# A change to a kernel

A Trainium2 kernel in raw Bass. Each change is traced through the code before it is run; then its result is given, and at the end why.

## The kernel

This version passes the check below. Parts that the changes do not touch are left out, as marked.

~~~python
from contextlib import ExitStack
import numpy as np
import concourse.bass as bass
from concourse import mybir
ALU = mybir.AluOpType
ACT = mybir.ActivationFunctionType
F32 = mybir.dt.float32
F32R = mybir.dt.float32r
BF16 = mybir.dt.bfloat16
U32 = mybir.dt.uint32
I32 = mybir.dt.int32
AX = mybir.AxisListType
P = 128
BATCH, SEQ = 16, 256
PAIR = 2
TOK = PAIR * SEQ
TILES = TOK // P
PASSES = BATCH // PAIR
HEADS, HD = 16, 8
GROUPS, QUAD = 4, 32
HPG = HEADS // GROUPS
V1 = HD + 1
V2 = 2 * V1
EXPERTS = 8
# ... lines 25 to 27 left out
MQH, MQD = 4, 32
MV1 = MQD + 1
BANKS = 4
# ... lines 31 to 38 left out
STAGES = {
# ... lines 40 to 53 left out
    "causal2": [("g", 1)] + HEADED,
    "mlp": [("g", 1), ("router", EXPERTS), ("up", FF0), ("down", FF0)],
    "arccos": [("q", P), ("k", P), ("v", P), ("o", P), ("bq", 1), ("bk", 1), ("bv", P), ("bo", 1)],
# ... lines 57 to 62 stand in the diff
        first, names = at, {}
        for name, width in parts:
            names[name] = (at, width)
# ... lines 66 to 68 left out
class Turn:
    def __init__(self, register, shift):
        self.register, self.shift = register, shift
    def count(self, per_pass, more):
        fixed = self.shift * per_pass + more
        return fixed if self.register is None else self.register * per_pass + fixed
class Signal:
    def __init__(self, sem, counts, ahead=0):
        self.sem, self.base, self.total, self.ahead = sem, {}, 0, ahead
        for stage in sorted(counts, key=ORDER.index):
            self.base[stage] = self.total
            self.total += counts[stage]
    def at(self, turn, stage, n=1):
        return turn.count(self.total, self.ahead + self.base[stage] + n)
    def before(self, turn):
        return turn.count(self.total, self.ahead)
ORDER = ["load", "causal0", "moe0", "causal1", "mqa", "moe1", "linear", "causal2", "mlp",
         "arccos", "qlora", "block0_in", "block0", "block1_in", "block1", "block2_in", "block2"]
CAUSAL = ("causal0", "causal1", "causal2")
# ... lines 88 to 106 stand in the diff
RESID = ["load", "causal0", "moe0", "causal1", "mqa", "moe1", "linear", "causal2", "mlp", "arccos",
         "block0_in", "block0", "block1_in", "block1", "block2_in", "block2"]
MROUNDS = PAIR * 3
MSETS = MROUNDS * 2
ESETS = PAIR * HPG
TRIOS = (3, 3, 2)
CSETS = GROUPS * len(TRIOS)
HEADW = SEQ + P
QSETS = PAIR * 2
UNITS = PAIR * 2
# ... lines 117 to 146 stand in the diff
    for half in halves:
        for _ in half:
            pass
# ... lines 150 to 206 stand in the diff
        self.part_hi = scratch[:, 6 * TOK:7 * TOK]
        self.parts = {s: [parts[:, j * TOK:(j + 1) * TOK] for j in range(HPG)] for s in HEADED_STAGES}
        self.parts["arccos"] = [] if self.front else [self.y[:], self.z[:], self.sq[:], self.cen[:]]
# ... lines 210 to 216 left out
        self.gate = scratch[:, 5 * TOK:7 * TOK].rearrange("p (s t) -> p s t", s=2)
        self.lg, self.pr, self.t8, self.wtok = (sb(n, [P, TILES, EXPERTS]) for n in ("lg", "pr", "t8", "wtok"))
# ... lines 219 to 225 stand in the diff
        self.resid = signal("resid", {r: 1 for r in RESID}, ahead=1)
        self.norm_mean = signal("norm_mean", {n: 1 for n in centred})
# ... lines 228 to 238 left out
        self.q_ready = signal("q_ready", {s: 2 for s in HEADED_STAGES + ("arccos",)} | {"mqa": 1})
        self.k_ready = signal("k_ready", {s: 2 for s in HEADED_STAGES + ("arccos",)} | {"mqa": 1})
# ... lines 241 to 246 stand in the diff
        self.negm_ready = signal("negm_ready", {s: 1 for s in CAUSAL + ("mqa",)})
        self.score_ps = signal("score_ps", {s: CSETS for s in CAUSAL} | {"linear": 2 * ESETS, "mqa": QSETS, "arccos": 2 * UNITS})
# ... lines 249 to 295 left out
        return self.z if stage in ("mqa", "causal2") else self.x
def build(nc, x_dram, w_dram, qw_dram, out_dram):
    cols, width = columns()
    with ExitStack() as ctx:
        def sb(name, shape, dt=F32):
            return ctx.enter_context(nc.sbuf_tensor(name, shape, dt))
        def sem(name):
# ... lines 303 to 336 stand in the diff
            src, _, centred, _, _, gain = NORMS[n]
            yield
            if centred:
                yield
                pe.wait_ge(*source(h, turn, n))
                nc.tensor.matmul(h.ps[:, centre_bank(n), :], C("centre"), h.buf[src][:], start=True, stop=True)\
                    .then_inc(h.norm_mean.sem, 1)
# ... lines 344 to 350 stand in the diff
            src, _, centred, eps, _, _ = NORMS[n]
            yield
# ... lines 353 to 356 left out
            else:
                yield
                act.wait_ge(*source(h, turn, n))
                nc.scalar.activation(h.sq[:], h.buf[src][:], ACT.Square).then_inc(h.norm_sq.sem, 1)
# ... lines 361 to 364 left out
            if n in TWICE:
                nc.scalar.activation(h.cen[:], h.ps[:, 1, :], ACT.Ln, scale=RMS_SCALE, bias=C("eps56")).then_inc(h.norm_ln.sem, 1)
                nc.scalar.activation(h.sq[:], h.ps[:, 1, :], ACT.Ln, bias=C(eps)).then_inc(h.norm_ln.sem, 1)
# ... lines 368 to 370 left out
            else:
                nc.scalar.activation(h.sq[:], h.ps[:, 1, :], ACT.Ln, bias=C(eps)).then_inc(h.norm_ln.sem, 1)
# ... lines 373 to 375 left out
        def norm_dve(dve, h, turn, n):
            src, dst, centred, _, _, gain = NORMS[n]
            yield
# ... lines 379 to 389 stand in the diff
                centred_x = h.ps[:, centre_bank(n), :]
                nc.vector.scalar_tensor_tensor(out=h.buf[dst][:], in0=centred_x, scalar=W(gain, "g"), in1=h.cen[:],
# ... lines 392 to 395 left out
            elif centred:
                nc.vector.tensor_tensor(h.buf[dst][:], h.ps[:, centre_bank(n), :], h.sq[:], ALU.mult).then_inc(h.norm_out.sem, 1)
# ... lines 398 to 403 stand in the diff
            for t in range(TILES):
                last = nc.tensor.matmul(h.ps[:, bank, t * n:(t + 1) * n], h.xn[:, t * P:(t + 1) * P], w,
                                        start=True, stop=True)
# ... lines 407 to 413 stand in the diff
                    pe.wait_ge(h.norm_out.sem, h.norm_out.at(turn, s, 2))
                last = nc.tensor.matmul(h.ps[:, g, :], W(s, "q")[:, g * P:(g + 1) * P], h.xn[:], start=True, stop=True)
# ... lines 416 to 428 left out
        def high_act(act, ps, high, sign, done):
            nc.scalar.activation(high.bitcast(F32R), ps, ACT.Copy, scale=C(sign)).then_inc(done.sem, 1)
# ... lines 431 to 433 left out
        def headed_project_act(act, h, turn, s):
            for i, (ps_sig, sign, high) in enumerate(((h.q_ps, "q_sign", h.q_high), (h.k_ps, "k_sign", h.k_high))):
                yield
                for c in range(2):
                    two = slice(2 * c, 2 * c + 2)
                    yield
                    act.wait_ge(ps_sig.sem, ps_sig.at(turn, s, c + 1))
                    if s == "linear":
                        nc.scalar.activation(h.rect[:, two, :], h.ps[:, two, :], ACT.Relu).then_inc(h.rect_ready.sem, 1)
# ... lines 443 to 450 left out
            nc.scalar.activation(h.v18[:].rearrange("p t h (c d) -> p (t h) c d", c=2)[:, :, :, 0:HD],
                                 values.unsqueeze(2).broadcast_to([P, TILES * HEADS, 2, HD]), ACT.Copy).then_inc(h.v_ready.sem, 1)
# ... lines 453 to 458 left out
        def split_queries_dve(dve, h, turn, s, src):
            for c in range(2):
                two = slice(2 * c, 2 * c + 2)
# ... lines 462 to 464 left out
        def split_keys_dve(dve, h, turn, s, src):
            for c in range(2):
                two = slice(2 * c, 2 * c + 2)
# ... lines 468 to 470 left out
        def mset(m):
            b, part, js = m // 6, m // 2 % 3, slice(2 * (m % 2), 2 * (m % 2) + 2)
# ... lines 473 to 507 left out
        def max_dve(dve, h, turn, s):
            for m in range(MSETS):
# ... lines 510 to 515 stand in the diff
                                        AX.X, ALU.max, negate=True).then_inc(h.max_done.sem, 1)
            yield from max_end_dve(dve, h, turn, s, MSETS)
# ... lines 518 to 526 left out
        def trio(e):
            g, i = e // len(TRIOS), e % len(TRIOS)
            first = sum(TRIOS[:i])
# ... lines 530 to 606 left out
        def linear_pv_pe(pe, h, turn, s, e):
# ... lines 608 to 616 left out
            for g in range(GROUPS):
                hd = HPG * g + j
                out = h.ps[rows(g, V2), 3, b * SEQ:(b + 1) * SEQ]
                first, second = h.v18[:, 2 * b, hd, :], h.v18[:, 2 * b + 1, hd, :]
# ... lines 621 to 676 left out
        def heads_out_pe(pe, h, turn, s):
            yield
            pe.wait_ge(h.part_ready.sem, h.part_ready.at(turn, s, UNITS if s == "arccos" else HPG))
# ... lines 680 to 686 stand in the diff
                last.then_inc(done.sem, 1)
            yield
            pe.wait_ge(h.yT_ready.sem, h.yT_ready.at(turn, s))
            nc.tensor.matmul(h.ps[:, 1, :], W(s, "o"), h.xn[:], start=True, stop=True).then_inc(h.o_ps.sem, 1)
        def heads_out_act(act, h, turn, s):
# ... lines 692 to 696 left out
            if s == "linear":
                nc.scalar.activation(recip, h.ps[:, 1, :], ACT.Ln, bias=C("lin_eps")).then_inc(h.den_ln.sem, 1)
# ... lines 699 to 703 left out
        def heads_out_dve(dve, h, turn, s):
# ... lines 705 to 707 left out
            nc.vector.tensor_tensor(h.xn[:], h.ps[:, 0, :], h.recip[s], ALU.mult).then_inc(h.yT_ready.sem, 1)
            yield from residual_dve(dve, h, turn, s)
        def residual_dve(dve, h, turn, s):
# ... lines 711 to 713 left out
            if s == "arccos":
                nc.vector.scalar_tensor_tensor(out=r[:], in0=h.ps[:, 1, :], scalar=W(s, "bo"), in1=r[:],
                                               op0=ALU.add, op1=ALU.add).then_inc(h.resid.sem, 1)
            else:
                nc.vector.tensor_tensor(r[:], r[:], h.ps[:, 1, :], ALU.add).then_inc(h.resid.sem, 1)
# ... lines 719 to 761 left out
        def mqa_out_pe(pe, h, turn, s):
# ... lines 763 to 769 left out
            nc.tensor.matmul(h.ps[:, 1, :], W(s, "o"), h.xn[:], start=True, stop=True).then_inc(h.o_ps.sem, 1)
        def mqa_out_act(act, h, turn, s):
            yield
            act.wait_ge(h.yT_ps.sem, h.yT_ps.at(turn, s))
# ... lines 774 to 780 stand in the diff
            values_pe(h, 2, W(s, "v"), MQD)
            for m in range(TILES):
# ... lines 783 to 857 left out
        def mqa_dve(dve, h, turn, s):
# ... lines 859 to 871 left out
                yield
                yield from mqa_norm_dve(dve, h, turn, s, b)
# ... lines 874 to 880 stand in the diff
            values_pe(h, 2, W(s, "v"), P)
            yield
            for i, (bank, square) in enumerate(((3, h.sq), (0, h.cen))):
                yield
                pe.wait_ge(h.arc_sq.sem, h.arc_sq.at(turn, s, i + 1))
                nc.tensor.matmul(h.ps[:, bank, :], C("blk8"), square[:], start=True, stop=True).then_inc(h.arc_norm_ps.sem, 1)
# ... lines 887 to 938 left out
        def arccos_act(act, h, turn, s):
# ... lines 940 to 956 left out
            for i, (sign, high) in enumerate((("q_sign", h.q_high), ("k_sign", h.k_high))):
                yield
                for c in range(2):
                    two = slice(2 * c, 2 * c + 2)
# ... lines 961 to 965 left out
            for u in range(UNITS):
                cosines = h.cosines[:, u % 2, :]
# ... lines 968 to 980 left out
        def arccos_sums_dve(dve, h, turn, s, u):
            yield
            dve.wait_ge(h.arc_pass.sem, h.arc_pass.at(turn, s, ARC_STEPS * (u + 1)))
            for kt in range(2):
                nc.vector.tensor_reduce(
                    h.nsum[:, kt, :].rearrange("p (g2 j) -> p j g2", g2=2),
                    h.cosines[:, u % 2, kt * 4 * TOK:(kt + 1) * 4 * TOK].rearrange("p (j g2 q) -> p j g2 q", g2=2, q=SEQ),
                    AX.X, ALU.add).then_inc(h.nsum_step.sem, 1)
# ... lines 989 to 999 left out
        def arccos_dve(dve, h, turn, s):
            yield
            dve.wait_ge(h.v_ps.sem, h.v_ps.at(turn, s))
            nc.vector.tensor_tensor(h.v9[:, :, :, 0:HD].rearrange("p t h d -> p (t h) d"),
                                    h.ps[:, 2, :].rearrange("p (h d) -> p h d", d=HD),
                                    W(s, "bv").unsqueeze(1).broadcast_to([P, TILES, P])
                                    .rearrange("p t (h d) -> p t h d", d=HD), ALU.add).then_inc(h.v_ready.sem, 1)
# ... lines 1007 to 1039 left out
                if 0 < u <= UNITS:
                    yield
            yield from heads_out_dve(dve, h, turn, s)
# ... lines 1043 to 1049 stand in the diff
            last.then_inc(h.logits_ps.sem, 1)
            if s == "moe0":
                yield
# ... lines 1053 to 1075 left out
        def router_act(act, h, turn, s):
# ... lines 1077 to 1091 left out
            else:
                yield
                act.wait_ge(h.wbc_ps.sem, h.wbc_ps.at(turn, s))
                nc.scalar.activation(h.wbc[:, 0:BANKS, :], h.ps[:], ACT.Copy).then_inc(h.wbc_ready.sem, 1)
        def router_dve(dve, h, turn, s):
            n = 0
            def step(ins, then_max=False):
# ... lines 1099 to 1102 left out
                if then_max:
                    dve.sem_inc(wait_carrier)
# ... lines 1105 to 1126 left out
            first, second = t8[:, :, 0:1], t8[:, :, 1:2]
# ... lines 1128 to 1166 left out
        def moe0_pe(pe, h, turn, s):
            yield from router_pe(pe, h, turn, s)
            w1, w2 = W(s, "w1"), W(s, "w2")
            for f in range(FSETS + 1):
# ... lines 1171 to 1181 left out
                if f > 0:
                    e, part = (f - 1) // 2, (f - 1) % 2
# ... lines 1184 to 1204 left out
        def moe0_dve(dve, h, turn, s):
            yield from router_dve(dve, h, turn, s)
            for e in range(EXPERTS):
# ... lines 1208 to 1214 left out
                nc.vector.scalar_tensor_tensor(out=h.tmp, in0=h.ps[:, 2 + e % 2, :], scalar=W(s, "b2")[:, e:e + 1],
                                               in1=h.wbc[:, e, :], op0=ALU.add, op1=ALU.mult).then_inc(h.ffn_taken.sem, 1)
# ... lines 1217 to 1219 left out
                nc.vector.tensor_tensor(h.x[:], h.x[:], h.tmp, ALU.add).then_inc(done.sem, 1)
# ... lines 1221 to 1249 left out
        def moe1_dve(dve, h, turn, s):
            yield from router_dve(dve, h, turn, s)
            for e in range(EXPERTS + 2):
# ... lines 1253 to 1262 left out
                if e > 0:
# ... lines 1264 to 1273 left out
                    yield
                    dve.wait_ge(h.ffn_taken.sem, h.ffn_taken.at(turn, s, f + 1))
# ... lines 1276 to 1283 stand in the diff
                yield
                if f > 0:
# ... lines 1286 to 1308 left out
        def mlp_dve(dve, h, turn, s):
# ... lines 1310 to 1316 left out
            nc.vector.tensor_tensor(h.z[:], h.z[:], h.tmp, ALU.add).then_inc(h.ffn_added.sem, 1)
            yield
            dve.wait_ge(h.ffn_added.sem, h.ffn_added.at(turn, s))
            nc.vector.tensor_tensor(h.x[:], h.x[:], h.z[:], ALU.add).then_inc(h.resid.sem, 1)
        def block_pe(pe, h, turn, s):
            i = int(s[-1])
            yield
            if i == 0:
                yield
                pe.wait_ge(h.norm_out.sem, h.norm_out.at(turn, "qlora"))
            else:
                pe.wait_ge(h.resid.sem, h.resid.at(turn, f"block{i - 1}"))
# ... lines 1329 to 1335 left out
        def block_act(act, h, turn, s):
# ... lines 1337 to 1342 left out
            nc.scalar.activation(h.sq[:], h.xn[:], ACT.Gelu, scale=W("qlora", "gamma")[:, i:i + 1],
                                 bias=W("qlora", "beta")[:, i:i + 1]).then_inc(h.gelu_ready.sem, 1)
        def block_dve(dve, h, turn, s):
# ... lines 1346 to 1349 left out
            nc.vector.tensor_scalar(h.y[:], h.ps[:, 2, :], bias[:, 2 * i:2 * i + 1], None, ALU.add).then_inc(h.resid.sem, 1)
# ... lines 1351 to 1354 left out
            nc.vector.scalar_tensor_tensor(out=out[:], in0=h.ps[:, 3, :], scalar=bias[:, 2 * i + 1:2 * i + 2],
                                           in1=h.z[:], op0=ALU.add, op1=ALU.add).then_inc(done.sem, 1)
            if i == 2:
                yield
                dve.wait_ge(h.lin_sum.sem, h.lin_sum.at(turn, s))
                nc.vector.tensor_tensor(h.z[:], h.x[:], h.y[:], ALU.add).then_inc(h.resid.sem, 1)
# ... lines 1361 to 1364 left out
            in_table[0] = name
        def run(eng, runs, stage_of, before_back=None):
# ... lines 1367 to 1431 stand in the diff
            pe.wait_ge(consts_ready, CONSTS)
            run(pe, PE_RUNS, {"norm": norm_pe, "causal": headed_pe, "linear": headed_pe, "mqa": mqa_pe, "moe0": moe0_pe,
                     "moe1": moe1_pe, "mlp": mlp_pe, "arccos": arccos_pe, "block": block_pe}, lora_pe)
        @block.scalar
        def _(act):
            act.wait_ge(loaded["const"], 16)
            act.wait_ge(consts_ready, CONSTS)
            run(act, ACT_RUNS, {"norm": norm_act, "causal": headed_act, "linear": headed_act, "mqa": mqa_act, "moe0": moe0_act,
# ... lines 1440 to 1446 stand in the diff
            dve.wait_ge(loaded["lora"], 16)
# ... lines 1448 to 1454 stand in the diff
            dve.wait_ge(loaded["const"], 16)
            dve.wait_ge(loaded["masks"], 16)
            nc.vector.tensor_copy(ident_bf[:], C("ident")).then_inc(consts_ready, 1)
            nc.vector.tensor_copy(mask_q[:], W("masks", "mask_q")).then_inc(consts_ready, 1)
            nc.vector.tensor_copy(before_bf[:], W("masks", "before")).then_inc(consts_ready, 1)
            nc.vector.tensor_copy(max_rows[:], C("max_rows")).then_inc(consts_ready, 1)
# ... lines 1461 to 1468 stand in the diff
    p = np.arange(P)
    head, dim = p // HD, p % HD
# ... lines 1471 to 1473 left out
    den = np.zeros((P, HPG, P), np.float32)
    for first in (0, V1):
        den[QUAD * (head // HPG) + first + HD, head % HPG, p] = 1.0
    dense = np.zeros((P, HPG, P), np.float32)
    for first in (0, V1):
# ... lines 1479 to 1487 left out
    return {"ident": np.eye(P, dtype=np.float32), "blk8": (head[:, None] == head[None, :]).astype(np.float32),
# ... lines 1489 to 1494 left out
            "iota": np.tile(np.arange(EXPERTS, dtype=np.float32), (P, 1)), "eps5": col(1e-5), "eps6": col(1e-6), "eps56": col(1e-11),
            "half": col(0.5), "one": col(1.0), "ln1024": col(np.log(1024.0)), "lin_eps": col(LIN_EPS), "den": den.reshape(P, -1), "dense": dense.reshape(P, -1)}
def _quadrants(w, rows_first):
    heads = w.reshape(P, HPG, GROUPS, HD).transpose(0, 2, 1, 3) if rows_first else w.reshape(P, GROUPS, HPG, HD)
    return np.tile(heads[:, :, :, None, :], (1, 1, 1, QUAD // HD, 1)).reshape(P, GROUPS * P)
# ... lines 1500 to 1506 left out
def kernel(**inputs):
# ... lines 1508 to 1516 left out
    both = {n: np.concatenate([a[f"L1_ffn_e{n}"], a[f"L1_ffn_s{n}"][None]], 0) for n in ("W1", "W2", "W3")}
    parts = {
# ... lines 1519 to 1524 left out
        "mqa": {"g": a["L1_ffn_g1"][:, None], "q": a["L1_ffn_Wq"].T, "k": np.tile(a["L1_ffn_Wkc"].T, (1, MQH)),
# ... lines 1526 to 1545 left out
    args.append(nc.dram_tensor("out_dram", (P, BATCH * SEQ), F32, kind="ExternalOutput").ap())
# ... lines 1547 to 1550 left out
~~~

## The check

Each version is built for the chip and then run in the instruction-level simulator with its race detector on. The run must end, and the outputs must be finite and agree with the reference within bounds. A version can fail by a data race, a semaphore race, a deadlock, NaN or inf, wrong values, a read of memory that it has not written, or a refusal by the build. The simulator fills memory that was never written with NaN and refuses most reads of bytes that still belong to an earlier tile.

## Change 1, to the kernel above

~~~diff
--- before.py
+++ after.py
@@ -57,6 +57,8 @@
     "qlora": [("bias", 6), ("gamma", 3), ("beta", 3)],
 }
 ONCE = ("masks", "lora")
+LOADS = {"const": ("const",), "masks": ("masks",), "first": ("causal0",), "moe0": ("moe0",), "front": ("causal1", "mqa", "moe1"),
+         "lora": ("lora",), "back": ("qlora", "linear"), "late": ("causal2", "mlp", "arccos")}
 def columns():
     out, at = {}, 0
     for stage, parts in STAGES.items():
@@ -88,19 +90,19 @@
 HEADED_STAGES = ("causal0", "causal1", "linear", "causal2")
 ATTENTION = HEADED_STAGES + ("mqa", "arccos")
 NORMS = {
-    "causal0": ("x", "xn", True, "eps5", ("resid", "load"), None),
-    "moe0": ("x", "xn", True, "eps5", ("resid", "causal0"), None),
-    "causal1": ("x", "xn", True, "eps5", ("resid", "moe0"), None),
-    "mqa": ("x", "xn", True, "eps5", ("resid", "causal1"), "mqa"),
-    "moe1": ("z", "xn", False, "eps6", ("resid", "mqa"), "moe1"),
-    "linear": ("x", "xn", True, "eps5", ("handed", "moe1"), None),
-    "causal2": ("x", "xn", True, "eps5", ("resid", "linear"), "causal2"),
-    "mlp": ("z", "xn", False, "eps6", ("resid", "causal2"), "mlp"),
-    "arccos": ("x", "xn", True, "eps5", ("resid", "mlp"), None),
-    "qlora": ("x", "z", True, "eps5", ("resid", "arccos"), None),
-    "block0": ("y", "xn", True, "eps5", ("resid", "block0_in"), None),
-    "block1": ("y", "xn", True, "eps5", ("resid", "block1_in"), None),
-    "block2": ("y", "xn", True, "eps5", ("resid", "block2_in"), None),
+    "causal0": ("x", "xn", True, "eps5", "load", None),
+    "moe0": ("x", "xn", True, "eps5", "causal0", None),
+    "causal1": ("x", "xn", True, "eps5", "moe0", None),
+    "mqa": ("x", "xn", True, "eps5", "causal1", "mqa"),
+    "moe1": ("z", "xn", False, "eps6", "mqa", "moe1"),
+    "linear": ("x", "xn", True, "eps5", "load", None),
+    "causal2": ("x", "xn", True, "eps5", "linear", "causal2"),
+    "mlp": ("z", "xn", False, "eps6", "causal2", "mlp"),
+    "arccos": ("x", "xn", True, "eps5", "mlp", None),
+    "qlora": ("x", "z", True, "eps5", "arccos", None),
+    "block0": ("y", "xn", True, "eps5", "block0_in", None),
+    "block1": ("y", "xn", True, "eps5", "block1_in", None),
+    "block2": ("y", "xn", True, "eps5", "block2_in", None),
 }
 TWICE = ("mqa", "causal2")
 RMS_SCALE = 1.0 + 1e-6
@@ -117,30 +119,19 @@
 UHEADS = HEADS // 2
 ARC_STEPS = 6
 FSETS = EXPERTS * 2
-PE_RUNS = (
-    1, 2, 1, 1, 1, 2, 2, 2, 2, 1, 2, 2, 2, 10, 1, 8, 1, 8, 1, 3, 3, 1, 2, 2, 2, 3, 2, 2, 1, 1, 1, 1, 1, 2, 2, 2,
-    1, 1, 1, 1, 1, 1, 1, 1, 1, 1, 1, 2, 2, 2, 1, 3, 2, 1, 2, 2, 1, 2, 1, 2, 1, 2, 1, 2, 2, 2, 1, 2, 1, 2, 2, 2,
-    1, 1, 1, 4, 1, 2, 2, 3, 1, 1, 2, 2, 2, 3, 1, 4, 1, 1, 1, 1, 2, 3, 1, 1, 2, 1, 1, 1, 2, 2, 1, 2, 2, 2, 1, 14,
-    3, 1, 2, 1, 2, 2, 1, 1, 1, 2, 2, 2, 1, 1, 1, 1, 4, 1, 2, 2, 2, 1, 1, 1, 5, 3, 2, 1, 1, 1, 4, 1, 70,
-)
-ACT_RUNS = (
-    1, 3, 2, 3, 3, 5, 3, 4, 2, 1, 1, 22, 2, 3, 2, 1, 2, 2, 14, 2, 2, 2, 2, 2, 1, 2, 2, 5, 2, 5, 2, 2, 3, 5, 2,
-    2, 3, 2, 1, 7, 2, 4, 7, 5, 4, 3, 4, 2, 4, 3, 4, 7, 5, 3, 3, 3, 4, 3, 12, 28, 15, 3, 2, 2, 3, 3, 4, 2, 1, 3,
-    1, 9, 2, 2, 2, 3, 2, 1, 72,
-)
-DVE_RUNS = (
-    1, 1, 1, 2, 2, 3, 3, 2, 3, 1, 4, 4, 2, 3, 2, 4, 4, 1, 4, 1, 4, 3, 4, 3, 2, 12, 2, 18, 2, 2, 2, 4, 4, 2, 3,
-    1, 2, 1, 1, 3, 2, 3, 2, 4, 2, 4, 2, 7, 2, 3, 1, 1, 1, 1, 1, 2, 1, 26, 2, 2, 3, 2, 2, 1, 1, 2, 5, 1, 4, 1, 4,
-    2, 10, 1, 5, 1, 1, 2, 2, 3, 74,
-)
+REGION = 62784
+PE_RUNS = {"fronts": (), "both": (0, 9999), "backs": ()}
+ACT_RUNS = {"fronts": (), "both": (0, 9999), "backs": ()}
+DVE_RUNS = {"fronts": (), "both": (0, 9999), "backs": ()}
 FRONT = [("norm", "causal0"), ("causal", "causal0"), ("norm", "moe0"), ("moe0", "moe0"), ("norm", "causal1"),
          ("causal", "causal1"), ("norm", "mqa"), ("mqa", "mqa"), ("norm", "moe1"), ("moe1", "moe1")]
 BACK = [("norm", "linear"), ("linear", "linear"), ("norm", "causal2"), ("causal", "causal2"),
         ("norm", "mlp"), ("mlp", "mlp"), ("norm", "arccos"), ("arccos", "arccos"), ("norm", "qlora"),
         ("block", "block0"), ("block", "block1"), ("block", "block2")]
 def weave(runs, halves):
-    for half in halves:
-        next(half)
+    if runs:
+        for half in halves:
+            next(half)
     for i, steps in enumerate(runs):
         for _ in range(steps):
             next(halves[i % 2], None)
@@ -150,57 +141,71 @@
 def in_turn(parts, turn, stage_of):
     for kind, name in parts:
         yield from stage_of[kind](turn, name)
+class Region:
+    def __init__(self, nc, ctx, name, size):
+        self.nc, self.ctx, self.name, self.size = nc, ctx, name, size
+        ctx.enter_context(nc.sbuf_tensor(f"{name}_region", [P, size // 4], F32))
+        self.base = nc.sbuf_base - size
+        self.v18 = ctx.enter_context(nc.sbuf_tensor(f"{name}_v18", [P, TILES, HEADS, V2], F32))
+        self.ps = ctx.enter_context(nc.psum_tensor(f"{name}_ps", [P, BANKS, 512], F32))
+        self.sems, self.spent = {}, {}
+    def sem(self, sig):
+        if sig not in self.sems:
+            self.sems[sig] = self.ctx.enter_context(self.nc.semaphore(f"{self.name}_{sig}"))
+        return self.sems[sig]
 class Half:
-    def __init__(self, nc, ctx, name, parts):
-        stages = {n for _, n in parts} | {f"block{i}_in" for i in range(3)} | {"load"}
-        self.front = parts is FRONT
+    def __init__(self, region, name, parts, passes):
+        nc = region.nc
+        stages = {n for _, n in parts} | {"load"}
+        self.front, self.region, self.passes = parts is FRONT, region, passes
         if not self.front:
-            stages -= {"load"}
-        else:
-            stages -= {f"block{i}_in" for i in range(3)}
+            stages |= {f"block{i}_in" for i in range(3)}
         norms = [n for kind, n in parts if kind == "norm"] + [n for kind, n in parts if kind == "block"]
-        def sb(buf, shape, dt=F32):
-            return ctx.enter_context(nc.sbuf_tensor(f"{name}_{buf}", shape, dt))
+        def sb(buf, shape, dt=F32, size=4):
+            out = nc.alloc_sbuf_tensor_at(f"{name}_{buf}", shape, dt, offset=region.base + used[0])
+            used[1] = used[0]
+            used[0] += -(-size * int(np.prod(shape[1:])) // 32) * 32
+            assert used[0] <= region.size, (name, buf, used[0])
+            return out
         def rounded(buf, shape, first=0):
-            return nc.alloc_sbuf_tensor_at(f"{name}_{buf}", shape, F32R, offset=last_at[0] + 4 * first)
-        def at_last(buf, shape):
-            out = sb(buf, shape)
-            last_at[0] = nc.sbuf_base - 4 * int(np.prod(shape[1:]))
-            return out
-        last_at = [0]
+            return nc.alloc_sbuf_tensor_at(f"{name}_{buf}", shape, F32R, offset=region.base + used[1] + 4 * first)
+        used = [0, 0]
         def signal(sig, counts, ahead=0):
             mine = {s: n for s, n in counts.items() if s in stages}
-            return Signal(ctx.enter_context(nc.semaphore(f"{name}_{sig}")), mine, ahead) if mine else None
-        self.ps = ctx.enter_context(nc.psum_tensor(f"{name}_ps", [P, BANKS, 512], F32))
+            if not mine:
+                return None
+            out = Signal(region.sem(sig), mine, region.spent.get(sig, ahead))
+            region.spent[sig] = out.ahead + passes * out.total
+            return out
+        self.ps = region.ps
         self.x = sb("x", [P, TOK])
         self.z = sb("z", [P, TOK])
         self.xn = sb("xn", [P, TOK])
         self.cen = sb("cen", [P, TOK])
         self.sq = sb("sq", [P, TOK])
-        self.qk = at_last("qk", [P, 2 * GROUPS, TOK])
+        self.qk = sb("qk", [P, 2 * GROUPS, TOK])
         qkr = rounded("qkr", [P, 2 * GROUPS, TOK])
         self.q4, self.k4 = self.qk[:, 0:GROUPS, :], self.qk[:, GROUPS:, :]
         self.q4r, self.k4r = qkr[:, 0:GROUPS, :], qkr[:, GROUPS:, :]
         self.wbc = self.qk
-        self.v18 = sb("v18", [P, TILES, HEADS, V2])
+        self.v18 = region.v18
         self.v9 = self.v18[:, :, :, 0:V1]
         if self.front:
             self.rden = sb("rden", [P, PAIR, 2 * MQH])
             self.v33 = sb("v33", [P, TILES, MV1])
             self.xin = sb("xin", [P, TOK])
             scratch = sb("scratch", [P, 7 * TOK])
-            parts = at_last("parts", [P, HPG * TOK])
+            parts = sb("parts", [P, HPG * TOK])
             self.split_parts = rounded("split_parts", [P, HPG * TOK])
             self.negm, self.maxTr = sb("negm", [P, TILES, P]), sb("maxTr", [P, TOK], F32R)
             self.ytok = scratch[:, 6 * TOK:7 * TOK].rearrange("p (t c) -> p t c", t=TILES)
         else:
             self.vs = sb("vs", [P, 2, UHEADS, V1])
             self.nsum = sb("nsum", [P, 2, UHEADS])
-            scratch = at_last("cosines", [P, 2 * 2 * UHEADS * SEQ])
+            scratch = sb("cosines", [P, 2 * 2 * UHEADS * SEQ])
             self.cosines = scratch[:, :].rearrange("p (u c) -> p u c", u=2)
             self.maxTr = rounded("maxTr", [P, TOK], 13 * TOK)
             self.split_parts = rounded("split_parts", [P, HPG * TOK], 8 * TOK)
-            self.scratch = scratch
             parts = scratch[:, 8 * TOK:12 * TOK]
             self.negm = scratch[:, 12 * TOK:13 * TOK].rearrange("p (t c) -> p t c", t=TILES)
             self.y = sb("y", [P, TOK])
@@ -219,7 +224,7 @@
         if self.front:
             self.ixf, self.oh1, self.oh2, self.ohs = (sb(n, [P, TILES, EXPERTS]) for n in ("ixf", "oh1", "oh2", "ohs"))
             self.ix = sb("ix", [P, TILES, EXPERTS], U32)
-            self.ohs_bf = sb("ohs_bf", [P, TILES, EXPERTS], BF16)
+            self.ohs_bf = sb("ohs_bf", [P, TILES, EXPERTS], BF16, 2)
         self.s1, self.s2, self.s3, self.s4 = (sb(n, [P, TILES, 1]) for n in ("s1", "s2", "s3", "s4"))
         self.buf = {"x": self.x, "z": self.z, "xn": self.xn, "y": None if self.front else self.y}
         centred = [n for n in norms if NORMS[n][2]]
@@ -241,6 +246,7 @@
         self.v_ready = signal("v_ready", {s: 1 for s in ATTENTION})
         self.max_ps = signal("max_ps", {s: MSETS for s in CAUSAL} | {"mqa": 2 * TILES})
         self.max_done = signal("max_done", {s: MSETS for s in CAUSAL} | {"mqa": 2 * TILES})
+        self.negm_clear = signal("negm_clear", {"causal2": 1})
         self.max_pair = signal("max_pair", {s: 1 for s in CAUSAL + ("mqa",)})
         self.negm_high = signal("negm_high", {s: 1 for s in CAUSAL + ("mqa",)})
         self.negm_ps = signal("negm_ps", {s: 1 for s in CAUSAL + ("mqa",)})
@@ -303,34 +309,47 @@
             return ctx.enter_context(nc.semaphore(name))
         skip = cols["const"][0]
         wts = sb("wts", [P, width - skip])
+        wts_base = nc.sbuf_base - 4 * (width - skip)
+        picks = {}
+        for n in ("den", "dense"):
+            first = cols["const"][2][n][0] - skip
+            picks[n] = nc.alloc_sbuf_tensor_at(f"picks_{n}", [P, HPG * P], F32R, offset=wts_base + 4 * first)
         weff = sb("weff", [P, 6 * P])
+        weff_int = nc.alloc_sbuf_tensor_at("weff_int", [P, 6 * P], I32, offset=nc.sbuf_base - 4 * 6 * P)
         ident_bf, mask_q, before_bf, ones_bf = (
             sb(n, [P, P], BF16) for n in ("ident_bf", "mask_q", "before_bf", "ones_bf"))
-        zero_bf = sb("zero_bf", [P, 1], BF16)
+        zero_bf, spare = sb("zero_bf", [P, 1], BF16), sb("spare", [P, 1])
         max_rows = sb("max_rows", [P, GROUPS], F32R)
-        picks = {n: sb(f"picks_{n}", [P, HPG * P], F32R) for n in ("den", "dense")}
-        front, back = Half(nc, ctx, "front", FRONT), Half(nc, ctx, "back", BACK)
-        once = back.scratch[:, 0:skip]
-        qint = back.scratch[:, skip:skip + 6 * P].bitcast(I32)
+        handed = [sb(f"handed{i}", [P, TOK]) for i in range(2)]
+        one, two = Region(nc, ctx, "one", REGION), Region(nc, ctx, "two", REGION)
+        one_front, two_front = Half(one, "front", FRONT, PASSES - 1), Half(two, "front2", FRONT, 1)
+        two_back, one_back = Half(two, "back", BACK, PASSES - 1), Half(one, "back2", BACK, 1)
+        def once_at(s):
+            first = cols["arccos" if s == "masks" else "causal2"][0] - skip
+            return wts[:, first:first + cols[s][1] - cols[s][0]]
         def W(stage, name):
             at, n = cols[stage][2][name]
-            return once[:, at:at + n] if stage in ONCE else wts[:, at - skip:at - skip + n]
+            if stage in ONCE:
+                return once_at(stage)[:, at - cols[stage][0]:at - cols[stage][0] + n]
+            return wts[:, at - skip:at - skip + n]
         def C(name):
             return W("const", name)
-        loaded = {s: sem(f"loaded_{s}") for s in STAGES}
+        loaded = {g: sem(f"loaded_{g}") for g in LOADS}
+        group = {s: g for g, stages in LOADS.items() for s in stages}
         qint_loaded = sem("qint_loaded")
         consts_ready = sem("consts_ready")
         wait_carrier = sem("wait_carrier")
         dequant_step = sem("dequant_step")
         lora_ps = sem("lora_ps")
         weff_ready = sem("weff_ready")
-        xin_loaded = sem("xin_loaded")
+        xin_loaded = {one_front: sem("xin_loaded"), two_front: sem("xin2_loaded")}
+        moved = sem("moved")
         out_stored = sem("out_stored")
+        def weights_of(s):
+            return loaded[group[s]], 16 * len(LOADS[group[s]])
         block = ctx.enter_context(nc.Block())
         def source(h, turn, n):
-            kind, after = NORMS[n][4]
-            sig = {"resid": h.resid, "handed": front.resid}[kind]
-            return sig.sem, sig.at(turn, after)
+            return h.resid.sem, h.resid.at(turn, NORMS[n][4])
         def centre_bank(n):
             return 3 if n in TWICE else 0
         def norm_pe(pe, h, turn, n):
@@ -344,7 +363,7 @@
             yield
             if gain:
                 yield
-                pe.wait_ge(loaded[gain], 16)
+                pe.wait_ge(*weights_of(gain))
             pe.wait_ge(h.norm_sq.sem, h.norm_sq.at(turn, n))
             nc.tensor.matmul(h.ps[:, 1, :], C("mean"), h.sq[:], start=True, stop=True).then_inc(h.norm_var.sem, 1)
         def norm_act(act, h, turn, n):
@@ -379,11 +398,13 @@
             if n == "causal0":
                 yield
                 dve.wait_ge(h.resid.sem, h.resid.before(turn))
-                dve.wait_ge(xin_loaded, turn.count(16, 16))
+                dve.wait_ge(xin_loaded[h], turn.count(16, 16))
                 nc.vector.tensor_copy(h.x[:], h.xin[:]).then_inc(h.resid.sem, 1)
-            if n == "causal2":
+            if n == "causal2" and h is two_back:
                 yield
                 dve.wait_ge(out_stored, turn.count(16, 16))
+            if n == "linear":
+                yield from take_over_dve(dve, h, turn)
             yield
             dve.wait_ge(h.norm_rstd.sem, h.norm_rstd.at(turn, n))
             if n in TWICE:
@@ -398,6 +419,21 @@
             else:
                 nc.vector.scalar_tensor_tensor(out=h.buf[dst][:], in0=h.buf[src][:], scalar=W(gain, "g"), in1=h.sq[:],
                                                op0=ALU.mult, op1=ALU.mult).then_inc(h.norm_out.sem, 1)
+        def take_over_dve(dve, h, turn):
+            yield
+            dve.wait_ge(h.resid.sem, h.resid.before(turn))
+            dve.wait_ge(two_front.resid.sem, two_front.resid.at(Turn(None, 0), "moe1"))
+            if h is one_back:
+                dve.wait_ge(one_front.resid.sem, one_front.resid.at(Turn(None, PASSES - 2), "moe1"))
+                nc.vector.tensor_copy(h.x[:], handed[1][:]).then_inc(h.resid.sem, 1)
+                return
+            dve.wait_ge(one_front.resid.sem, one_front.resid.at(turn, "moe1"))
+            dve.wait_ge(moved, turn.count(1, 1))
+            nc.vector.tensor_copy(h.x[:], handed[0][:]).then_inc(h.resid.sem, 1)
+            if turn.register is not None:
+                yield
+                dve.wait_ge(h.resid.sem, h.resid.at(turn, "load"))
+                nc.vector.tensor_copy(handed[0][:], handed[1][:]).then_inc(moved, 1)
         def rows(j, n):
             return slice(QUAD * j, QUAD * j + n)
         def values_pe(h, bank, w, n):
@@ -407,7 +443,7 @@
             last.then_inc(h.v_ps.sem, 1)
         def headed_project_pe(pe, h, turn, s):
             yield
-            pe.wait_ge(loaded[s], 16)
+            pe.wait_ge(*weights_of(s))
             pe.wait_ge(h.norm_out.sem, h.norm_out.at(turn, s))
             for g in range(GROUPS):
                 if g == centre_bank(s) and s in TWICE:
@@ -510,6 +546,9 @@
                 yield
                 b, qt, keys, g0, ng, js = mset(m)
                 yield
+                if m == 0 and not h.front:
+                    nc.vector.memset(h.negm[:], 0.0).then_inc(h.negm_clear.sem, 1)
+                    dve.wait_ge(h.negm_clear.sem, h.negm_clear.at(turn, s))
                 dve.wait_ge(h.max_ps.sem, h.max_ps.at(turn, s, m + 1))
                 into = max_columns(h, slice(2 * b + qt, 2 * b + qt + 1), 0)[:, 0, js, g0:g0 + ng]
                 nc.vector.tensor_reduce(into, h.ps[:, js, :].rearrange("p j (g k) -> p j g k", k=keys),
@@ -680,7 +719,7 @@
             for bank, pick, done in ((1, "den", h.den_ps), (0, "dense", h.yT_ps)):
                 for j in range(HPG):
                     if s == "arccos":
-                        part, chosen = h.parts[s][j], C(pick)[:, j * P:(j + 1) * P]
+                        part, chosen = h.parts[s][j], picks[pick][:, j * P:(j + 1) * P].bitcast(F32)
                     else:
                         part, chosen = h.split_parts[:, j * TOK:(j + 1) * TOK], picks[pick][:, j * P:(j + 1) * P]
                     last = nc.tensor.matmul(h.ps[:, bank, :], chosen, part, start=(j == 0), stop=(j == HPG - 1))
@@ -774,7 +813,7 @@
             nc.scalar.activation(h.xn[:], h.ps[:, 0, :], ACT.Copy).then_inc(h.yT_ready.sem, 1)
         def mqa_pe(pe, h, turn, s):
             yield
-            pe.wait_ge(loaded[s], 16)
+            pe.wait_ge(*weights_of(s))
             pe.wait_ge(h.norm_out.sem, h.norm_out.at(turn, s))
             nc.tensor.matmul(h.ps[:, 0, :], W(s, "q"), h.xn[:], start=True, stop=True).then_inc(h.q_ps.sem, 1)
             nc.tensor.matmul(h.ps[:, 1, :], W(s, "k"), h.xn[:], start=True, stop=True).then_inc(h.k_ps.sem, 1)
@@ -874,7 +913,7 @@
             yield from residual_dve(dve, h, turn, s)
         def arccos_pe(pe, h, turn, s):
             yield
-            pe.wait_ge(loaded[s], 16)
+            pe.wait_ge(*weights_of(s))
             pe.wait_ge(h.norm_out.sem, h.norm_out.at(turn, s))
             nc.tensor.matmul(h.ps[:, 0, :], W(s, "q"), h.xn[:], start=True, stop=True).then_inc(h.q_ps.sem, 1)
             nc.tensor.matmul(h.ps[:, 1, :], W(s, "k"), h.xn[:], start=True, stop=True).then_inc(h.k_ps.sem, 1)
@@ -1043,7 +1082,7 @@
         def router_pe(pe, h, turn, s):
             yield
             pe.wait_ge(h.norm_out.sem, h.norm_out.at(turn, s))
-            pe.wait_ge(loaded[s], 16)
+            pe.wait_ge(*weights_of(s))
             for t in range(TILES):
                 last = nc.tensor.matmul(h.ps[:, 0, t * EXPERTS:(t + 1) * EXPERTS], h.xn[:, t * P:(t + 1) * P],
                                         W(s, "router"), start=True, stop=True)
@@ -1276,8 +1315,10 @@
                     nc.vector.tensor_tensor(h.z[:], h.z[:], h.tmp, ALU.add).then_inc(h.ffn_added.sem, 1)
             yield
             dve.wait_ge(h.ffn_added.sem, h.ffn_added.at(turn, s, EXPERTS + 1))
-            dve.wait_ge(back.resid.sem, back.resid.before(turn))
-            nc.vector.tensor_tensor(back.x[:], h.x[:], h.z[:], ALU.add).then_inc(h.resid.sem, 1)
+            into = handed[0] if h is one_front and turn.register is None else handed[1]
+            if turn.register is not None:
+                dve.wait_ge(moved, turn.count(1, 1))
+            nc.vector.tensor_tensor(into[:], h.x[:], h.z[:], ALU.add).then_inc(h.resid.sem, 1)
         def mlp_pe(pe, h, turn, s):
             yield from router_pe(pe, h, turn, s)
             for f in range(3):
@@ -1367,65 +1408,70 @@
             def half(h, parts, turn):
                 return in_turn(parts, turn, {kind: lambda t, s, f=f: f(eng, h, t, s) for kind, f in stage_of.items()})
             table(None)
-            weave((), [half(front, FRONT, Turn(None, 0))])
+            weave(runs["fronts"], [half(one_front, FRONT, Turn(None, 0)), half(two_front, FRONT, Turn(None, 0))])
             table(None)
             if before_back:
                 before_back(eng)
-            with eng.Fori(0, PASSES - 1) as i:
-                weave(runs, [half(front, FRONT, Turn(i, 1)), half(back, BACK, Turn(i, 0))])
+            with eng.Fori(0, PASSES - 2) as i:
+                weave(runs["both"], [half(one_front, FRONT, Turn(i, 1)), half(two_back, BACK, Turn(i, 0))])
             table(None)
-            weave((), [half(back, BACK, Turn(None, PASSES - 1))])
+            weave(runs["backs"], [half(two_back, BACK, Turn(None, PASSES - 2)), half(one_back, BACK, Turn(None, 0))])
         @block.sync
         def _(sp):
             def load(s):
                 first, end, _ = cols[s]
-                into = once[:, first:end] if s in ONCE else wts[:, first - skip:end - skip]
-                sp.dma_start(into, w_dram[:, first:end]).then_inc(loaded[s], 16)
+                into = once_at(s) if s in ONCE else wts[:, first - skip:end - skip]
+                sp.dma_start(into, w_dram[:, first:end]).then_inc(loaded[group[s]], 16)
             def load_x(p, tokens):
                 if not isinstance(p, Turn):
                     p = Turn(None, p)
-                sp.wait_ge(front.resid.sem, front.resid.at(p, "load"))
+                sp.wait_ge(one_front.resid.sem, one_front.resid.at(p, "load"))
                 sp.sem_inc(wait_carrier)
-                sp.dma_start(front.xin[:], x_dram[:, tokens]).then_inc(xin_loaded, 16)
-            def store(p, tokens):
-                sp.wait_ge(back.resid.sem, back.resid.at(p, "block2"))
+                sp.dma_start(one_front.xin[:], x_dram[:, tokens]).then_inc(xin_loaded[one_front], 16)
+            def store(h, p, tokens):
+                sp.wait_ge(h.resid.sem, h.resid.at(p, "block2"))
                 sp.sem_inc(wait_carrier)
-                sp.dma_start(out_dram[:, tokens], back.z[:]).then_inc(out_stored, 16)
+                sp.dma_start(out_dram[:, tokens], h.z[:]).then_inc(out_stored, 16)
             load("const")
             load("masks")
-            sp.dma_start(front.xin[:], x_dram[:, 0:TOK]).then_inc(xin_loaded, 16)
+            sp.dma_start(one_front.xin[:], x_dram[:, 0:TOK]).then_inc(xin_loaded[one_front], 16)
+            sp.dma_start(two_front.xin[:], x_dram[:, TOK:2 * TOK]).then_inc(xin_loaded[two_front], 16)
             for s in ("causal0", "moe0", "causal1", "mqa", "moe1"):
                 load(s)
-            load_x(0, slice(TOK, 2 * TOK))
+            load_x(0, slice(2 * TOK, 3 * TOK))
             load("lora")
-            sp.dma_start(qint, qw_dram).then_inc(qint_loaded, 16)
-            for s in ("qlora", "linear", "causal2", "mlp", "arccos"):
+            sp.dma_start(weff_int[:], qw_dram).then_inc(qint_loaded, 16)
+            for s in ("qlora", "linear"):
                 load(s)
-            with sp.Fori(0, PASSES - 2) as i:
-                load_x(Turn(i, 1), bass.ds(i * TOK + 2 * TOK, TOK))
-                store(Turn(i, 0), bass.ds(i * TOK, TOK))
-            for p in range(PASSES - 2, PASSES):
-                store(Turn(None, p), slice(p * TOK, (p + 1) * TOK))
+            sp.wait_ge(weff_ready, 1)
+            sp.sem_inc(wait_carrier)
+            for s in ("causal2", "mlp", "arccos"):
+                load(s)
+            with sp.Fori(0, PASSES - 3) as i:
+                load_x(Turn(i, 1), bass.ds(i * TOK + 3 * TOK, TOK))
+                store(two_back, Turn(i, 0), bass.ds(i * TOK, TOK))
+            for p in range(PASSES - 3, PASSES - 1):
+                store(two_back, Turn(None, p), slice(p * TOK, (p + 1) * TOK))
+            store(one_back, Turn(None, 0), slice((PASSES - 1) * TOK, PASSES * TOK))
             sp.wait_ge(out_stored, (PASSES + 1) * 16)
         @block.gpsimd
         def _(pool):
-            nc.gpsimd.memset(front.v18[:], 1.0).then_inc(consts_ready, 1)
-            nc.gpsimd.memset(back.v18[:], 1.0).then_inc(consts_ready, 1)
+            for h in (one_front, two_front):
+                nc.gpsimd.memset(h.v18[:], 1.0).then_inc(consts_ready, 1)
+                nc.gpsimd.memset(h.negm[:], 0.0).then_inc(consts_ready, 1)
+                nc.gpsimd.memset(h.v33[:], 1.0).then_inc(consts_ready, 1)
             nc.gpsimd.memset(zero_bf[:], 0.0).then_inc(consts_ready, 1)
-            nc.gpsimd.memset(front.negm[:], 0.0).then_inc(consts_ready, 1)
-            nc.gpsimd.memset(back.negm, 0.0).then_inc(consts_ready, 1)
-            nc.gpsimd.memset(front.v33[:], 1.0).then_inc(consts_ready, 1)
-            nc.gpsimd.memset(back.z[:], 0.0).then_inc(out_stored, 16)
-        CONSTS = 13
+            nc.gpsimd.memset(spare[:], 0.0).then_inc(out_stored, 16)
+        CONSTS = 14
         def lora_pe(pe):
             pe.wait_ge(loaded["lora"], 16)
             for i in range(6):
-                last = nc.tensor.matmul(back.ps[:, i // 4, i % 4 * P:(i % 4 + 1) * P],
+                last = nc.tensor.matmul(two_back.ps[:, i // 4, i % 4 * P:(i % 4 + 1) * P],
                                         W("lora", "la")[0:RANK, i * P:(i + 1) * P],
                                         W("lora", "lb")[0:RANK, i * P:(i + 1) * P], start=True, stop=True)
             last.then_inc(lora_ps, 1)
             pe.wait_ge(weff_ready, 1)
-            pe.wait_ge(loaded["qlora"], 16)
+            pe.wait_ge(*weights_of("qlora"))
         @block.tensor
         def _(pe):
             pe.wait_ge(loaded["const"], 16)
@@ -1440,7 +1486,7 @@
                       "moe1": moe1_act, "mlp": mlp_act, "arccos": arccos_act, "block": block_act})
         def dequant_dve(dve):
             dve.wait_ge(qint_loaded, 16)
-            nc.vector.tensor_copy(weff[:], qint).then_inc(dequant_step, 1)
+            nc.vector.tensor_copy(weff[:], weff_int[:]).then_inc(dequant_step, 1)
             dve.wait_ge(dequant_step, 1)
             nc.vector.tensor_scalar(weff[:], weff[:], 1.0 / 7.5, -1.0, ALU.mult, ALU.add).then_inc(dequant_step, 1)
             dve.wait_ge(dequant_step, 2)
@@ -1448,7 +1494,7 @@
             nc.vector.tensor_tensor(weff[:], weff[:], W("lora", "scale"), ALU.mult).then_inc(dequant_step, 1)
             dve.wait_ge(dequant_step, 3)
             dve.wait_ge(lora_ps, 1)
-            nc.vector.tensor_tensor(weff[:], weff[:], back.ps[:, 0:2, :].rearrange("p a b -> p (a b)")[:, 0:6 * P], ALU.add)\
+            nc.vector.tensor_tensor(weff[:], weff[:], two_back.ps[:, 0:2, :].rearrange("p a b -> p (a b)")[:, 0:6 * P], ALU.add)\
                 .then_inc(weff_ready, 1)
         @block.vector
         def _(dve):
@@ -1461,8 +1507,9 @@
             nc.vector.tensor_copy(ones_bf[:], W("masks", "ones")).then_inc(consts_ready, 1)
             for name in picks:
                 nc.vector.tensor_copy(picks[name][:], C(name)).then_inc(consts_ready, 1)
-            nc.vector.memset(front.x[:], 0.0).then_inc(front.resid.sem, 1)
-            nc.vector.memset(back.x[:], 0.0).then_inc(back.resid.sem, 1)
+            for h in (one_front, two_front):
+                nc.vector.memset(h.x[:], 0.0).then_inc(h.resid.sem, 1)
+            nc.vector.memset(handed[1][:], 0.0).then_inc(moved, 1)
             run(dve, DVE_RUNS, {"norm": norm_dve, "causal": headed_dve, "linear": headed_dve, "mqa": mqa_dve, "moe0": moe0_dve,
                       "moe1": moe1_dve, "mlp": mlp_dve, "arccos": arccos_dve, "block": block_dve}, dequant_dve)
 def _constants():
~~~

### Trace

1. Hunks in order.
- `LOADS` groups the weight loads, one semaphore per group.
- `NORMS`: the source becomes a stage of the half's own `resid`; "linear" waits on "load".
- `REGION = 62784`; run tables become `()`, `(0, 9999)`, `()`; `weave` primes only if `runs` is non-empty.
- `Region` owns an SBUF block, `v18`, 4 PSUM banks and shared semaphores. `Half` places buffers by `alloc_sbuf_tensor_at`; signals chain through `spent`.
- New signal `negm_clear`.
- `picks` (F32R) alias the `wts` columns den/dense; `weff_int` (I32) aliases `weff`; new `handed[0..1]`, `spare`; four halves on two regions; masks and lora are placed from the first arccos column and the first causal2 column of `wts` on.
- `weights_of` waits; `xin_loaded` per front; the `out_stored` wait only for `two_back`; `take_over_dve`.
- `max_dve`: memset of `negm` for back halves.
- arccos reads `picks[...].bitcast(F32)`.
- `moe1_dve` writes `handed`, waits on `moved`.
- `run`: both fronts, `Fori(0, 6)`, both backs. SP loads and stores re-indexed. Pool memsets, `CONSTS = 14`, `dequant_dve` from `weff_int`, initial DVE memsets.

2. `consts_ready`. Pool gives 2×3 + 1 = 7. DVE gives ident, mask_q, before, max_rows, ones (5) and two picks = 7. The sum is 14, equal to `CONSTS`.

3. Order on each engine. With `()`, `weave` drains `one_front` then `two_front`. With `(0, 9999)` both halves are primed by one `next`, the back runs fully, then the front is drained. So each trip is back(i), then front(i+1). Back(i) needs front(i), finished in the previous trip or the prologue. The three engines share this order, so no cycle comes from the weave.

4. `resid` counts. A front has total 6 (load, causal0, moe0, causal1, mqa, moe1); a back has 11 (load, linear, causal2, mlp, arccos, six block entries). Region one: `one_front` ahead 1, 7 passes, ends at 43; `one_back.ahead` = 43, equal to `one_front.resid.at(Turn(None, 6), "moe1")` = 36+1+6 = 43. Region two: `two_front` ends at 7; `two_back.ahead` = 7, and `before(Turn(i,0))` = 11i+7. The initial memsets of `h.x` supply the 1 in each region. The chains meet.

5. Handover and `moved`. The memset of `handed[1]` gives moved = 1. Prologue: pass 0 goes to `handed[0]`, pass 1 (`two_front`) to `handed[1]`. Trip 0: the back waits moved ≥ 1, copies `handed[0]`, waits its "load" count 8, copies `handed[1]` to `handed[0]`, moved = 2. The front, `Turn(0,1)`, waits `count(1,1)` = 2, then writes pass 2 to `handed[1]`. Trip 1 must move pass 2; its wait is `one_front.resid.at(Turn(1,0), "moe1")` = 6+1+6 = 13, the end of the front of trip 0. Trip 5 takes pass 5 and moves pass 6; its front writes pass 7. Epilogue: `two_back` waits moved ≥ 7, reached after six moves, takes pass 6; `one_back` takes pass 7 from `handed[1]` after 43. Data and order agree. The memset of `handed[1]` against the prologue write by `two_front` has no direct wait on `moved`, but it precedes on the DVE many waited instructions of a whole pass.

6. SP indices. `xin` of one: pass 0, pass 2 after "load" of turn 0, then trips i = 0..4 load passes 3..7. That is 7 loads for 7 turns, each issued after the previous copy, so the wait `count(16,16)` is met by one DMA at a time. Stores: `two_back` turns 0..4, then 5 and 6, then `one_back` to pass 7. In trip i the store waits back(i), which precedes front(i+1) on the engines; `load_x(Turn(i,1))` comes before it in SP order and waits "load" of front turn i+1, which does not depend on the store. Back(i+1) waits `out_stored` ≥ 16(i+1)+16, given by that store. No cycle. The last two stores can overlap on `out_stored`, but only the final count 144 = 16 + 8×16 is awaited after them.

7. Aliased weight columns. Masks sit in the arccos columns (4P+1+1+P+1 = 643 wide). The late loads follow `sp.wait_ge(weff_ready, 1)`, which comes after the DVE read of `W("lora","scale")` and after `lora_ps`. The mask copies finish before `consts_ready` = 14, which PE awaits before `lora_ps`. The overwrite is ordered. The widths of masks, lora and `HEADED` are left out, so the fit is not checked. SP reaches the `weff_ready` wait after `load_x(0)` and the lora, qint, qlora and linear loads, so `lora_pe` is served.

8. Group semaphores. `weights_of` waits for the full 48 or 32. The Trainium skill, "DMA: Bandwidth & Descriptors", states only the full count means all data landed; these waits use it. DVE and ACT waits on `loaded` in left-out lines cannot be seen; the printed ones name "const", "masks", "lora", all single-load groups.

9. PSUM of `lora_pe`. It writes banks 0 and 1 of region two after `two_front`, waiting only on `loaded["lora"]`. Does a DVE or ACT read of those banks by `two_front` moe1 remain in flight? Before the change `back.ps` was untouched at that point. Now PE issues these matmuls straight after its last moe1 matmul, whose result DVE still has to take. The banks of moe1 are left out; the result bank in `moe0_dve` is `2 + e % 2`. A race is possible and not shown.

10. Region reuse, front to back. `take_over_dve` waits for the front's last `resid` before writing `h.x`, and the back's PE and ACT start from "load". `v18` is shared and its ones columns persist. `negm` of a back lies at scratch 12–13 TOK, within `cosines` (16 TOK). The memset at `m == 0` has no wait before it; the preceding DVE instructions are the key splits, and earlier users of those bytes are stages already retired through `resid`. `z` of the back is written in causal2's norm before use. Left-out linear-stage lines may read bytes now holding front data under other names; not decidable.

11. Space. Front: 5×2048 + 16384 + 64 + 544 + 2048 + 14336 + 8192 + 2048 + 2048 = 55904 plus small buffers. Back: 10240 + 16384 + 576 + 64 + 32768 + 2048 = 62080, plus 4×128 = 62592, plus 4×32 = 62720, within 62784 by 64 bytes; lines 210 to 216 are left out. The total with `wts` cannot be formed. Semaphores are shared per region, so their number rises only from one set per half kind to two unions.

12. F32R operands. `picks` is written in place as F32R by `tensor_copy(picks[name][:], C(name))`, source and destination identical, then read as F32R. The same bytes were first written by the const DMA as F32. The arccos read through `bitcast(F32)` reads under the name last written. `weff_int` is written by DMA and converted in place into `weff`, exact overlap. The Trainium skill does not say whether the build accepts F32R bytes that a plain DMA also wrote. Other `C(...)` columns stay under `wts`.

13. Weighing. Counts, handover and indices close on printed lines. Open points include the `lora_pe` write of step 9, the F32R aliasing of step 12 and the tight region of step 11; none is shown to fail. The riskiest closed access is the late load over masks and lora, closed by `sp.wait_ge(weff_ready, 1)`. The forecast is a pass by a narrow margin, with a data race the likeliest alternative.

Verdict before the run: it passes the check (chance of passing: 45 in 100).

### Result

The version passed the check.

## Why change 1 passed

A near version read memory that it had not written, or went out of bounds:

~~~text
RuntimeError: Attempt to read data for sbuf tensor back_v18_119 (id: 89) accessed memory that's potentially conflicting with
  - front2_v18_89 (line 164, 
~~~

From that version to this one:

~~~diff
--- before.py
+++ after.py
@@ -120,5 +120,5 @@
 ARC_STEPS = 6
 FSETS = EXPERTS * 2
-REGION = 67392
+REGION = 62784
 PE_RUNS = {"fronts": (), "both": (0, 9999), "backs": ()}
 ACT_RUNS = {"fronts": (), "both": (0, 9999), "backs": ()}
@@ -147,4 +147,5 @@
         ctx.enter_context(nc.sbuf_tensor(f"{name}_region", [P, size // 4], F32))
         self.base = nc.sbuf_base - size
+        self.v18 = ctx.enter_context(nc.sbuf_tensor(f"{name}_v18", [P, TILES, HEADS, V2], F32))
         self.ps = ctx.enter_context(nc.psum_tensor(f"{name}_ps", [P, BANKS, 512], F32))
         self.sems, self.spent = {}, {}
@@ -165,5 +166,5 @@
             used[1] = used[0]
             used[0] += -(-size * int(np.prod(shape[1:])) // 32) * 32
-            assert used[0] <= region.size
+            assert used[0] <= region.size, (name, buf, used[0])
             return out
         def rounded(buf, shape, first=0):
@@ -188,5 +189,5 @@
         self.q4r, self.k4r = qkr[:, 0:GROUPS, :], qkr[:, GROUPS:, :]
         self.wbc = self.qk
-        self.v18 = sb("v18", [P, TILES, HEADS, V2])
+        self.v18 = region.v18
         self.v9 = self.v18[:, :, :, 0:V1]
         if self.front:
@@ -246,4 +247,5 @@
         self.max_ps = signal("max_ps", {s: MSETS for s in CAUSAL} | {"mqa": 2 * TILES})
         self.max_done = signal("max_done", {s: MSETS for s in CAUSAL} | {"mqa": 2 * TILES})
+        self.negm_clear = signal("negm_clear", {"causal2": 1})
         self.max_pair = signal("max_pair", {s: 1 for s in CAUSAL + ("mqa",)})
         self.negm_high = signal("negm_high", {s: 1 for s in CAUSAL + ("mqa",)})
@@ -545,4 +547,7 @@
                 b, qt, keys, g0, ng, js = mset(m)
                 yield
+                if m == 0 and not h.front:
+                    nc.vector.memset(h.negm[:], 0.0).then_inc(h.negm_clear.sem, 1)
+                    dve.wait_ge(h.negm_clear.sem, h.negm_clear.at(turn, s))
                 dve.wait_ge(h.max_ps.sem, h.max_ps.at(turn, s, m + 1))
                 into = max_columns(h, slice(2 * b + qt, 2 * b + qt + 1), 0)[:, 0, js, g0:g0 + ng]
@@ -715,5 +720,5 @@
                 for j in range(HPG):
                     if s == "arccos":
-                        part, chosen = h.parts[s][j], C(pick)[:, j * P:(j + 1) * P]
+                        part, chosen = h.parts[s][j], picks[pick][:, j * P:(j + 1) * P].bitcast(F32)
                     else:
                         part, chosen = h.split_parts[:, j * TOK:(j + 1) * TOK], picks[pick][:, j * P:(j + 1) * P]
~~~

The weak place is `v18`. `headed_project_act` writes only `[:, :, :, 0:HD]` of each half of the 18 columns, while `linear_pv_pe` reads the whole row `h.v18[:, 2 * b, hd, :]`. In the printed lines, columns 8 and 17 get their ones only from `nc.gpsimd.memset(h.v18[:], 1.0)`, which now runs only for `one_front` and `two_front`. The kernel before the change was protected by a separate allocation and `nc.gpsimd.memset(back.v18[:], 1.0)`, which the change removes.

`self.v18 = region.v18` keeps it right: front and back of a region use one tensor, allocated outside the reused block, so the back reads ones written under the same name.

The near version kept `sb("v18", [P, TILES, HEADS, V2])` in each half, inside the region. Its `REGION` is larger by 67392 − 62784 = 4608 = 4×16×18×4 bytes. `back_v18` then overlay `front2_v18`, the pair in the message. The rule comes from the check and the message: most reads of bytes that still belong to an earlier tile are refused. The message names no instruction; the read is likely the matmul in `linear_pv_pe`.

Both tensors start 26624 bytes into the region, so on a chip the ones would likely survive; not run. The simulator pass settles nothing about the chip.

The trace in hindsight. Step 10 decided it with "`v18` is shared and its ones columns persist", though it did not name the Pool memset, and step 13 ranked the late weight load as the riskiest closed access. Step 8 is false in "waits for the full 48 or 32": for causal0 and moe0, single-load groups, `weights_of` gives 16. The counts 14, 43, 7, 144, 643, 55904 and 62720 recount correctly. Steps 7, 8, 9, 10 (`z`, linear stage) and 11 rested on left-out lines. The result settles that `lora_pe` raised no race in the simulator (step 9), that the region fits (step 11), and that the build accepts the F32R alias (step 12).

To carry over. When two phases are placed on the same SBUF bytes with `alloc_sbuf_tensor_at`, list the columns that are written only once at start-up, such as the ones in `v18`. Check that the later phase reads them through the same tensor, or rewrites them under its own name first.
